# A change to a kernel

A Trainium2 kernel in raw Bass. Each change is traced through the code before it is run; then its result is given, and at the end why.

## The inputs

The reference program's inputs, by name, type and shape:

~~~text
x: float32 [6250, 128]
src: int32 [200000]
dst: int32 [200000]
edge_attr_128: float32 [200000, 128]
L0_gnn_W: float32 [128, 128]
L0_gnn_att_src: float32 [4, 32]
L0_gnn_att_dst: float32 [4, 32]
L0_gnn_bias: float32 [128]
L1_gnn_We: float32 [128, 128]
L1_gnn_be: float32 [128]
L1_gnn_W1: float32 [256, 128]
L1_gnn_b1: float32 [128]
L1_gnn_W2: float32 [128, 128]
L1_gnn_b2: float32 [128]
~~~

## The kernel

This version passes the check below. Parts that the changes do not touch are left out, as marked.

~~~python
import concourse.bass as bass
from concourse import mybir
from contextlib import ExitStack
FP32 = mybir.dt.float32
INT32 = mybir.dt.int32
BF16 = mybir.dt.bfloat16
ALU = mybir.AluOpType
ACT = mybir.ActivationFunctionType
AX = mybir.AxisListType
N = 6250
E = 200000
C = 128
# ... lines 13 to 16 left out
NP = 125
NT = N // NP
SPLIT = 112
J = 18
GE = 128 * J
NG = -(-E // GE)
# ... lines 23 to 26 left out
assert 0 < DUP < GE and NG % 2 == 1 and NG % 3 == 0 and NP * NT == N
NQ = NT // 2
assert NT % 2 == 0 and NQ % 2 == 1
X_CHUNKS = ((0, 10), (10, 30), (30, NT))
TAB_CHUNKS = 5
assert NQ % TAB_CHUNKS == 0
# ... lines 33 to 38 left out
assert NX >= N // WIN and NX % 2 == 0
DUMMY = N
TAB = C + H + 1
TW = TAB + H
ROW = 144
NK = 3
DL = H + NK * H // 2
QN = 3
QUART = J // QN
FIN = 18
MAGIC = 0x5f3759df
ST = TAB + C
NB = -(-N // 128)
WN = 7
WD = 96
KW = NB * WN
HP = 7
NPARTS = 7
PLACE = (WD - WN) * HP
OFF = KW // 2
KE = KW + KW % 2
CW = 50
LASTW = N - (NB - 1) * 128
# ... lines 62 to 67 stand in the diff
FARHI = 1 << 20
PROW = 4480
assert NB < CW and OFF <= 256 and NB % 3 == 1 and NB * 128 <= NPAD and GE == J * 128
assert NPARTS * HP == NB
Y_LOAD = (32, 35, 41, 53)
EARLY = len(Y_LOAD)
JOB0 = 39
JOBS = 45
assert JOBS % 3 == 0
# ... lines 77 to 82 stand in the diff
for _lo, _hi, _loop in SPANS:
    assert not _loop or len({(parts_of(g - 1), parts_of(g), parts_of(g + 1)) for g in range(_lo, _hi)}) == 1
def gnn_kernel(nc, x, src, dst, attr, W, att_src, att_dst, bias0, We, be, W1, b1, W2, b2, out):
    ctx = ExitStack()
    with ctx:
        def sb(name, shape, dt=FP32):
            return ctx.enter_context(nc.sbuf_tensor(name, shape, dt))
        def sem(name):
            return ctx.enter_context(nc.semaphore(name))
        def dram(name, shape, dt=FP32):
            return nc.dram_tensor(name, shape, dt, kind="Internal").ap()
        table0 = dram("table0", [N, ROW])
        table1 = dram("table1", [N, C])
        dlogit = dram("dlogit", [NPAD, DL])
        peak = dram("peak", [NPAD, H])
        sums0 = dram("sums0", [NPAD, ST])
        sums1 = dram("sums1", [NPAD, C])
# ... lines 100 to 105 left out
        def shared(shape, dt=FP32):
# ... lines 107 to 112 left out
            assert taken[0] <= PROW
# ... lines 114 to 125 left out
        assert BIGW >= NT * ST
        big = sb("big", [128, BIGW])
        V = [big[:, b * J * ROW:(b + 1) * J * ROW].rearrange("p (j c) -> p j c", c=ROW) for b in range(2)]
        o = 2 * J * ROW
        AT = [big[:, o + b * J * C:o + (b + 1) * J * C].rearrange("p (j c) -> p j c", c=C) for b in range(2)]
        o += 2 * J * C
        SEL = [big[:, o + b * SELW:o + (b + 1) * SELW].rearrange("p (j w) -> p j w", w=WIN)
# ... lines 133 to 139 left out
        assert 2 * CPAD + 960 <= 2 * SELW and 3 * CPAD <= 2 * J * ROW
# ... lines 141 to 144 left out
        assert 2 * ADW <= NT * C
# ... lines 146 to 155 left out
        assert Y1 >= ADW and Y1 + BLK + YPW + C <= NT * ROW and 2 * AEW + YPW <= NT * C
        assert EARLY * PARTW + 2 * YPW <= PROW
        def split_rows(tile, at):
            return tile[:, at:at + YPW].bitcast(BF16).rearrange("p (h c) -> p h c", c=NK * C)
        def block_rows(tile, at, parts_):
            return tile[:, at:at + parts_ * PARTW].bitcast(BF16).rearrange("p (q x) -> p q x", q=parts_)
# ... lines 162 to 171 left out
        assert T2 + ADW <= BIGW and ADW <= NT * C - YPW
# ... lines 173 to 180 left out
        assert NG * J <= J * WIN
# ... lines 182 to 212 left out
        before = sb("before", [128, NG])
# ... lines 214 to 239 left out
        wew = sb("wew", [128, C])
# ... lines 241 to 292 left out
        fhT = sb("fhT", [128, 2 * C])
# ... lines 294 to 313 left out
        finY = pa[0][:, 256:256 + C]
        ptH = pt[0][:, :].bitcast(BF16)
        pab = [pt[1][:, 0:KW], pa[1][:, 0:KW], pt[0][:, 0:KW]]
        jobP = pt[0][:, 0:NK * C]
        def chunk_bank(c):
            return pab[0 if c == J - 1 else c % 3]
        pay = [pv[0], pv[1], pt[1]]
        relP = [pt[1][:, :].bitcast(BF16), pv[1][:, :].bitcast(BF16)]
        wps = pm[:, 400:400 + H * J].rearrange("p (j c) -> p j c", c=H)
        S = {}
        def s(name):
            if name not in S:
                S[name] = sem(name)
            return S[name]
        names = """x_in0 x_in1 x_in2 idx_dst consts_in prep pool_c unit_z iota_p pad_z pad_out rank_b w_t w_tc
            beb_done stats chain ln_a ln_sq ln_b h_ready h_tr h_trc h_mm h_ev split_dd d_f pmasks shifted
            masks base_i ext ext_cols ext_mm ext_done row_z row_in row_int row_k row_w row_tr row_key col_mm
# ... lines 331 to 337 stand in the diff
        for n_ in names:
            s(n_)
        block = ctx.enter_context(nc.Block())
        def nodes(ap, width_from, width_to):
            return ap[0:N, width_from:width_to].rearrange("(p t) c -> p t c", t=NT)
        def after(eng, sm, n, lag=0):
            if isinstance(n, int) and n - lag < 0:
                return
            eng.wait_ge(sm, n + (1 - lag))
        def after_dma(eng, sm, count):
            if isinstance(count, int) and count <= 0:
                return
            eng.wait_ge(sm, count * 16)
        def pairs(eng, body, count):
            for b in range(2):
                body(b, b, 0)
            with eng.Fori(1, count) as it:
# ... lines 355 to 385 left out
        def _(sp):
# ... lines 387 to 436 left out
                         allow_slow_non_contiguous=True).then_inc(s("at_in"), 16)
            sp.dma_start(nexti[left:left + 1, RT - 1:RT], dst[end:end + 1].rearrange("(a e) -> a e", a=1))\
                .then_inc(s("at_in"), 16)
            sp.wait_ge(s("pad_z"), 1)
            pads = NPAD - N
            zero = init[:, H:H + 1]
            for ap, wd in ((dlogit, DL), (peak, H), (sums0, ST), (sums1, C)):
                rows = ap[N:NPAD, :].rearrange("(p q) c -> p (q c)", p=75)
                n_el = pads // 75 * wd
                done = 0
                while done < n_el:
                    k = min(n_el - done, ST - C - H)
                    sp.dma_start(rows[:, done:done + k], init[0:75, H:H + k]).then_inc(s("pad_out"), 16)
                    done += k
            def load_places_of(n, b, it, start):
                after_dma(sp, s(f"gat{b}"), it * J)
                sp.sem_inc(s("turn"), 1)
# ... lines 454 to 460 stand in the diff
                load_places_of(n, b, it, start)
                load_attributes(n, b, start)
            sp.sem_inc(s("y_out"), 16)
            for b in range(2):
                load_edges(b, b, 0, b * GE)
            for lo, hi in ((0, SPLIT), (SPLIT, NP)):
                sp.dma_start(nodes(sums0, C, ST)[lo:hi],
                             init[lo:hi, :].rearrange("p (a c) -> p a c", a=1).to_broadcast([hi - lo, NT, ST - C]))\
                    .then_inc(s("tab_out"), 16)
            for i in range(TAB_CHUNKS):
                sp.wait_ge(s("h_ev"), NQ // TAB_CHUNKS * (i + 1))
                ts = slice(NT // TAB_CHUNKS * i, NT // TAB_CHUNKS * (i + 1))
                for lo, hi in ((0, SPLIT), (SPLIT, NP)):
                    sp.dma_start(nodes(table0, 0, ROW)[lo:hi, ts, :], tab[lo:hi, ts, :])\
                        .then_inc(s("tab0_out"), 16)
                for lo, hi in ((0, SPLIT), (SPLIT, NP)):
                    sp.dma_start(nodes(sums0, 0, C)[lo:hi, ts, :], tab[lo:hi, ts, 0:C]).then_inc(s("tab_out"), 16)
# ... lines 478 to 486 left out
            def load_rows(n):
                after(sp, s("look"), n, 1)
                sp.dma_start(selT, rel[bass.DynSlice(n * J, J), :].rearrange("(a j) e -> a (j e)", a=1)
                             .to_broadcast([128, GE])).then_inc(s("rel_in"), 16)
# ... lines 491 to 501 left out
            def store_sums(n, base):
                after(sp, s("merged"), n)
# ... lines 504 to 512 left out
            def store_adjacency(n, b, like=0):
                head = sp.value_load(heads[0:1, bass.DynSlice(n, 1)], min_val=0, max_val=N - 1)
                sp.wait_ge(s("ab_ev"), n * J + (NEND if isinstance(n, int) and n == NG - 1 else J))
                after_dma(sp, s("adj_out"), n)
                if parts_of(like + 1):
                    sp.sem_inc(s("turn"), 1)
                    sp.wait_ge(s("aw_in"), n * 16 + (48 - JOB0 * 16))
                sp.dma_start(adj[:, :, bass.DynSlice(head, WD), :].rearrange("q l d h -> l q (d h)"), adjE[b])\
                    .then_inc(s("adj_out"), 16)
# ... lines 522 to 531 left out
            def load_job(n, like):
                parts_ = parts_of(like + 1)
                if parts_:
                    sp.wait_ge(s("adj_out"), n * 16 - 16)
                    sp.sem_inc(s("turn"), 1)
                    after(sp, s("jb_mm"), n + 1 - JOB0, 1)
                    sp.sem_inc(s("turn"), 1)
                    at = n * 128 + (128 - JOB0 * 128)
                    sp.dma_start(jobA[:, 0:parts_, :], adj[0:parts_, :, bass.DynSlice(at, 128), :]
                                 .rearrange("q l d h -> l q (d h)")).then_inc(s("aw_in"), 16)
            def store_job(n, like):
                if parts_of(like):
                    after(sp, s("jb_ev"), n - JOB0)
                    sp.sem_inc(s("turn"), 1)
                    at = n * 128 - JOB0 * 128
                    sp.dma_start(zpart[bass.DynSlice(at, 128), :], zp).then_inc(s("zp_out"), 16)
            sp.wait_ge(s("rel_c"), 3)
            sp.dma_start(rel[0:full, :].rearrange("(t r) e -> r t e", r=128), relT[:, 0:RT - 1, :])\
                .then_inc(s("rel_out"), 16)
            sp.dma_start(rel[full:NG * J, :], relT[0:NG * J - full, RT - 1, :]).then_inc(s("rel_out"), 16)
# ... lines 552 to 554 left out
            sp.wait_ge(s("rel_out"), 32)
# ... lines 556 to 558 left out
            def item(n, b, it, like):
                base = base_of(n)
                before_first = isinstance(n, int) and n == 0
                last = isinstance(n, int) and n == NG - 1
# ... lines 563 to 572 left out
                if not isinstance(n, int) or n + 2 < NG - 1:
# ... lines 574 to 576 left out
                if ahead is not None:
# ... lines 578 to 582 left out
                if ahead is not None:
# ... lines 584 to 589 left out
                if not (isinstance(n, int) and n < 2):
# ... lines 591 to 612 left out
            sp.wait_ge(s("adj_out"), 16 * NG)
# ... lines 614 to 636 left out
            def load_idx(n, b, it, start):
                sp.wait_ge(s(f"gat{b}"), (it + PAST[b]) * (16 * J))
                sp.sem_inc(s("turn"), 1)
                sp.dma_start(idx2[b][:, :], src[bass.DynSlice(start, GE)].rearrange("(p j) -> p j", j=J))\
                    .then_inc(s(f"idx{b}"), 16)
            def extra_item(n, b, it):
# ... lines 643 to 649 left out
                sp.sem_inc(s("turn"), 1)
            def sum_again(n, base):
# ... lines 652 to 656 left out
                sp.sem_inc(s("turn"), 1)
            def again_item2(n, b, it):
                load_idx(n, b, it, n * GE if not isinstance(n, int) or n < NG - 1 else LAST)
# ... lines 660 to 663 left out
            with sp.If(uncovered(sp) > 0):
# ... lines 665 to 674 left out
                sp.sem_inc(s("z_store"), 16)
# ... lines 676 to 683 left out
                sp.sem_inc(s("turn"), 1)
        @block.gpsimd
        def _(pool):
# ... lines 687 to 751 left out
            nc.gpsimd.tensor_copy(step[:, :], nexti[:, :]).then_inc(s("step_b"), 1)
            pool.wait_ge(s("step_b"), 1)
            nc.gpsimd.tensor_tensor(step[:, :], step[:, :], drowf[:, :, 0], ALU.subtract).then_inc(s("step_b"), 1)
            pool.wait_ge(s("step_b"), 2)
            pool.affine_select(out=step[:, :], in_=step[:, :], compare_op=ALU.is_ge, fill=1.0, base=NCH - 2,
                               pattern=[[-128, RT]], channel_multiplier=-1).then_inc(s("step_b"), 1)
            pool.wait_ge(s("step_b"), 3)
            bound = wcol[:, RT + 1:2 * RT + 1]
            nc.gpsimd.tensor_scalar(bound, step[:, :], -4.0, None, ALU.add).then_inc(s("step_b"), 1)
            pool.wait_ge(s("step_b"), 4)
            nc.gpsimd.tensor_tensor(bound, bound, bound, ALU.mult).then_inc(s("step_b"), 1)
            pool.wait_ge(s("step_b"), 5)
            nc.gpsimd.tensor_scalar(bound, bound, -3.0, None, ALU.add).then_inc(s("step_b"), 1)
            nc.gpsimd.tensor_scalar(step[:, :], step[:, :], float(-NB), None, ALU.mult).then_inc(s("step_b"), 1)
            pool.wait_ge(s("row_int"), 4)
            nc.gpsimd.tensor_copy(lor[:, :, :], lor[:, :, :].bitcast(INT32)).then_inc(s("row_k"), 1)
            nc.gpsimd.tensor_copy(hirow.bitcast(FP32), hirow).then_inc(s("row_k"), 1)
            nc.gpsimd.tensor_copy(srow.bitcast(FP32), srow).then_inc(s("row_k"), 1)
# ... lines 770 to 779 stand in the diff
                        .then_inc(s(f"{gat}{b}"), 16)
            pool.wait_ge(s("tab0_out"), 32 * TAB_CHUNKS)
            def item(n, b, it):
                gather(b, it, ROW, table0, idx, "gat", "idx", n)
            def extra_item(n, b, it):
                gather(b, it, ROW, table0, idx, "gat", "idx", n)
            pool.wait_ge(s("row_tr"), RT)
            groups(pool, item)
            def first_item2(n, b, it):
                pool.wait_ge(s("ay_f"), n + (NB - 1))
                gather(b, it + PAST[b], C, table1, idx2, "gat", "idx")
            with pool.If(uncovered(pool) > 0):
                extra_pairs(pool, extra_item)
                pool.wait_ge(s("tab1_out"), 64)
                pool.sem_inc(s("turn"), 1)
                for b in range(2):
                    gather(b, PAST[b], C, table1, idx2, "gat", "idx")
                with pool.Fori(1, NG // 2) as it:
# ... lines 798 to 801 left out
                pool.sem_inc(s("turn"), 1)
        @block.scalar
        def _(act):
# ... lines 805 to 819 left out
            a(wew[:, :], pt[1][:, 128:256], ACT.Copy, "w_tc")
# ... lines 821 to 830 left out
            def node0(q, b, it):
                after(act, s("h_tr"), q, 2)
                for i in range(2):
                    ins = normalise(q * 2 + i, b, i)
                ins.then_inc(s("h_ready"), 1)
# ... lines 836 to 847 left out
            for i, lo, hi, rows in ((0, 0, 8, 128), (1, 8, RT - 1, 128), (1, RT - 1, RT, NG * J - (RT - 1) * 128)):
                act.wait_ge(s("rel_tr"), i + 1)
                a(relT[0:rows, lo:hi, :], relP[i][0:rows, (lo - 8 * i) * 128:(hi - 8 * i) * 128]
                  .rearrange("p (t e) -> p t e", e=128), ACT.Copy, "rel_c")
            def normalise_window(m):
                after(act, s("nmr_f"), m)
                a(fh[:, :], fx[:, :], ACT.Relu, "h_f", scale=fy0[:, 0:1], bias=fnm[:, 0:1])
            def evacuate_window(m):
                after(act, s("ftr_f"), m)
                a(fhT[:, :], finT, ACT.Copy, "ht_f")
            def load_places(n, lo, hi):
                _, at = nc.values_load_multi_w_load_instructions(
                    offs[0:1, bass.DynSlice(n * OW + lo, hi - lo)], engines=[mybir.EngineType.Activation], min_val=0,
                    max_val=PLACE, skip_runtime_bounds_check_because="each is clipped to these bounds where it is made")
                return at
            def keep_adjacency(n, b, lo, hi):
                if isinstance(n, int) and n == NG - 1:
# ... lines 865 to 871 stand in the diff
                      chunk_bank(c).rearrange("p (q x) -> p q x", q=NPARTS), ACT.Copy, "ab_ev")
            def y_part(c, k):
                if k == 0:
                    act.wait_ge(s(f"yl{max(c, EARLY - 1)}"), 16 * (c + 1) if c < EARLY else 16)
                    a(yt[c][:, :, 0:C], yf[c], ACT.Copy, "ys0")
                else:
                    after(act, s("ysr"), c)
                    a(yt[c][:, :, C:2 * C], yf[c], ACT.Copy, "ys1")
            def item(n, b, it, like=0, is_extra=False):
                finish_before = not is_extra and not (isinstance(n, int) and n == 0)
                after(act, s("thruT_b"), n)
                if not (isinstance(n, int) and n == 0):
                    act.wait_ge(s("tails_b"), n)
                a(thruT[:, :], thruP, ACT.Copy, "thru_c")
                if finish_before:
# ... lines 887 to 894 stand in the diff
                    keep_adjacency(n, b, 0, 3)
                else:
                    after(act, s("look"), n, 1)
                    for r in range(3):
                        act.wait_ge(s("sttr"), n * 3 + (r + 1 - 3 * NG))
                        a(selT[:, r * 768:(r + 1) * 768], ptH[:, 0:768], ACT.Copy, "stcp")
                after(act, s("fd_b"), n)
                a(fold[b][:, :], fd[:, :], ACT.Exp, "fold_b")
                if finish_before:
                    normalise_window(n - 1)
                if not is_extra:
                    keep_adjacency(n, b, 3, 6)
                if like - 2 in Y_LOAD:
                    y_part(Y_LOAD.index(like - 2), 1)
                act.wait_ge(s("lks_b"), n * 5 + 5)
                a(wps, lre[:, :, :], ACT.Exp, "wp_b")
                a(V[b][:, :, C:C + H], lre[:, :, :], ACT.Exp, "w_b")
# ... lines 912 to 928 left out
            def item2(w, k, it):
                rows = LASTW if isinstance(w, int) and w == NB - 1 else 128
                after(act, s("zt_f"), w)
                a(fhT[:, 0:rows], pt[0][:, 0:rows], ACT.Relu, "zu_f", bias=b1s[:, 0:1])
# ... lines 933 to 946 left out
            with act.If(uncovered(act) > 0):
                act.sem_inc(s("stcp"), 1)
# ... lines 949 to 955 left out
        def _(pe):
# ... lines 957 to 969 left out
            def project0(q, b):
                after(pe, s("h_trc"), q)
                for i in range(2):
                    ins = nc.tensor.matmul(pv[b][0:NP, i * TW:(i + 1) * TW], hT[b][:, i, 0:NP], wcat[:, :],
                                           start=True, stop=True)
                ins.then_inc(s("h_mm"), 1)
            def node0(q, b, it):
                after(pe, s("h_ready"), q)
                after(pe, s("h_trc"), q, 2)
                for i in range(2):
                    ins = nc.tensor.transpose(pt[b][:, i * 128:i * 128 + NP], hb[b][0:NP, i, :],
                                              ident[0:NP, 0:NP])
                ins.then_inc(s("h_tr"), 1)
                if not (isinstance(q, int) and q == 0):
# ... lines 984 to 1005 left out
            for k in range(3):
                cut = min(128, KE - k * 128)
                ins = nc.tensor.transpose(iotaK[:, k * 128:k * 128 + cut], iotah[0:cut, k * 128:(k + 1) * 128],
                                          identH[0:cut, 0:cut])
            ins.then_inc(s("iota_p"), 1)
# ... lines 1011 to 1029 left out
            for i, (lo, hi) in enumerate(((0, 8), (8, RT))):
                for t in range(lo, hi):
                    cut = min(128, NG * J - t * 128)
                    ins = nc.tensor.transpose(relP[i][0:cut, (t - lo) * 128:(t - lo + 1) * 128],
                                              relv[:, t * 128:t * 128 + cut, 0], identH[:, :])
                ins.then_inc(s("rel_tr"), 1)
            pe.wait_ge(s("ext_cols"), 2)
            nc.tensor.matmul(pv[0][0:1, 256:257], wide[:, :], ones[:, 0:1], start=True, stop=True)\
                .then_inc(s("col_mm"), 1)
            pe.wait_ge(s("colr_b"), 1)
            pe.wait_ge(s("row_key"), 3 * RT)
            pe.wait_ge(s("iota_p"), 6)
            pe.wait_ge(s("ext_done"), 6)
            pe.wait_ge(s("rel_c"), 3)
            def dve_read_lookups(n):
                pe.wait_ge(s("lks_b"), n * 5 + 1)
            def transpose_window(m):
                if not (isinstance(m, int) and m == NG - 1):
                    dve_read_lookups(m + 1)
                after(pe, s("h_f"), m)
                after(pe, s("y_f"), m, 1)
                after(pe, s("merged"), m)
                nc.tensor.transpose(finT[:, 0:C], fh[:, :], ident[:, :])
                nc.tensor.transpose(finT[:, C:2 * C], state[:, TAB:ST], ident[:, :]).then_inc(s("ftr_f"), 1)
# ... lines 1054 to 1060 stand in the diff
                        pe.wait_ge(s("oh_b"), m * 9 + 3 * (c // 6 + 1))
                    if not (isinstance(m, int) and m == 0 and c < 3):
                        behind = {0: 0, J - 1: 1}.get(c, 2)
                        pe.wait_ge(s("ab_ev"), m * J + (c - behind))
                    if c == 2 and parts_of(like):
                        after(pe, s("jb_ev"), m - JOB0)
                    alone = isinstance(m, int) and m == 0 and c == 0
                    to = chunk_bank(c)
                    ins = nc.tensor.matmul(to, ohl[:, c, :], ohk[:, c, 0:KW], start=True, stop=alone)
                    if not alone:
                        ins = nc.tensor.matmul(to.rearrange("p (q x) -> p q x", q=NPARTS)[:, :, 0:HP],
# ... lines 1072 to 1078 stand in the diff
                if lo >= hi:
                    return
                if lo == 0:
                    if isinstance(n, int):
                        pe.wait_ge(s("ys2"), parts_of(like))
                    pe.wait_ge(s("aw_in"), n * 16 + (16 - JOB0 * 16))
                    pe.wait_ge(s("ab_ev"), n * J - (J - 15))
                for i in range(lo, hi):
                    q, h = divmod(i, HP)
                    ins = nc.tensor.matmul(jobP, jobT[:, q, :, h], yt[q][:, h, :], start=(i == 0),
                                           stop=(i == total - 1))
                if hi == total:
                    ins.then_inc(s("jb_mm"), 1)
            def item(n, b, it, like=0, is_extra=False):
                finish_before = not is_extra and not (isinstance(n, int) and n == 0)
                def attribute_sums(lo, hi):
                    for j in range(lo, hi):
                        ins = nc.tensor.matmul(sumA[b], SEL[b][:, j, :], AT[b][:, j, :],
                                               start=(j == 0), stop=(j == J - 1))
                    return ins
# ... lines 1099 to 1111 left out
                if is_extra:
                    for r in range(3):
                        pe.wait_ge(s("stcp"), n * 3 + (r + 1 - 3 * NG))
                        for q in range(6):
                            ins = nc.tensor.transpose(ptH[:, q * 128:(q + 1) * 128], selH[:, 6 * r + q, :],
                                                      identH[:, :])
                        ins.then_inc(s("sttr"), 1)
# ... lines 1119 to 1121 left out
                for j in range(J):
                    ins = nc.tensor.matmul(mg, selH[:, j, :], peaks[:, j, :], start=(j == 0), stop=(j == J - 1))
                ins.then_inc(s("mg_b"), 1)
                if not is_extra:
                    adjacency(n, 0, 3, like)
                after(pe, s("selc_b"), n)
                pe.wait_ge(s(f"attr{b}"), it * 16 + 16)
                after(pe, s("merged"), n, 2)
                attribute_sums(0, 3)
                pe.wait_ge(s("sh_b"), n * 5 + 5)
                if is_extra:
                    pe.wait_ge(s("stcp"), n * 3 + (4 - 3 * NG))
                else:
                    after(pe, s("selt_b"), n)
                for j in range(J):
                    ins = nc.tensor.matmul(lk[:, j, :], selT[:, j * 128:(j + 1) * 128], parts[b],
                                           start=True, stop=True)
# ... lines 1139 to 1145 stand in the diff
                    adjacency(n, 6, 9)
                after(pe, s("w_b"), n)
                for q in range(QN):
                    if q == QN - 1 and finish_before:
                        project_window(n - 1)
                    pe.wait_ge(s("vw_b"), n * QN + (q + 1))
# ... lines 1152 to 1158 stand in the diff
            adjacency(NG - 1, 15, 18)
            transpose_window(NG - 1)
            project_window(NG - 1)
            def project1(t, b):
                pe.wait_ge(s("h_trc"), t + (NQ + 1))
                nc.tensor.matmul(pv[b][0:NP, 0:C], hT[b][:, 0, 0:NP], w1a[:, :], start=True, stop=False)
                nc.tensor.matmul(pv[b][0:NP, 0:C], hT[b][:, 1, 0:NP], wew[:, :], start=False, stop=True)\
                    .then_inc(s("h_mm"), 1)
            def node1(t, b, it):
                after(pe, s("y_ready"), t)
                n = t + NQ
                pe.wait_ge(s("h_ready"), n + 1)
                pe.wait_ge(s("h_trc"), n - 1)
                nc.tensor.transpose(pt[b][:, 0:NP], hb[b][0:NP, 0, :], ident[0:NP, 0:NP])
                nc.tensor.transpose(pt[b][:, 128:128 + NP], hb[b][0:NP, 1, :], ident[0:NP, 0:NP])\
                    .then_inc(s("h_tr"), 1)
                if not (isinstance(t, int) and t == 0):
                    project1(t - 1, 1 - b)
            def transpose_z(w, k):
                rows = LASTW if isinstance(w, int) and w == NB - 1 else 128
# ... lines 1179 to 1181 left out
            def project_z(w):
                rows = LASTW if isinstance(w, int) and w == NB - 1 else 128
                after(pe, s("zu_f"), w)
                after(pe, s("zo_f"), w, 1)
                nc.tensor.matmul(pa[0][0:rows, 0:C], fhT[:, 0:rows], w2s[:, :], start=True, stop=True)\
                    .then_inc(s("zy_f"), 1)
            def item2(w):
# ... lines 1189 to 1194 left out
                for i in range(total):
# ... lines 1196 to 1203 left out
                    ins = nc.tensor.matmul(pay[k][0:rows, 0:NK * C], winT[k][:, q, 0:rows, h], yt[q][:, h, :],
                                           start=(i == 0), stop=(i == total - 1))
                ins.then_inc(s("ay_f"), 1)
# ... lines 1207 to 1210 left out
            def again_item2(n, b, it):
                after(pe, s("mo_f"), n)
                pe.wait_ge(s(f"gat{b}"), (it + PAST[b]) * (16 * J) + 16 * J)
                if not (isinstance(n, int) and n < 2):
                    pe.wait_ge(s("z_add"), n + (NB - 1))
                for j in range(J):
                    ins = nc.tensor.matmul(pv[b][:, 0:C], SEL[b][:, j, :], V[b][:, j, 0:C],
                                           start=(j == 0), stop=(j == J - 1))
                ins.then_inc(s("ay_f"), 1)
# ... lines 1220 to 1235 left out
        def _(dve):
            v = nc.vector
            count = [0]
            def link(ins):
                count[0] += 1
                ins.then_inc(s("chain"), 1)
# ... lines 1242 to 1280 left out
            def node0(q, b, it):
                after(dve, s("h_tr"), q)
                v.tensor_copy(hT[b][:, :, 0:NP], transposed(b)).then_inc(s("h_trc"), 1)
                if not (isinstance(q, int) and q == 0):
# ... lines 1285 to 1337 left out
            def estep(ins):
                ins.then_inc(s("ext"), 1)
# ... lines 1340 to 1345 left out
            assert 1 << shift_by == WIN
# ... lines 1347 to 1394 left out
            for c, at in enumerate(Y_LOAD):
                estep(v.tensor_scalar(extw[0:1, JOBS + c:JOBS + c + 1], firsts[0:1, at - 2:at - 1], -1.0,
# ... lines 1397 to 1406 left out
            def equal(to, count, width, pairs_):
                v_in = iotaK[:, 0:width].rearrange("p (a w e) -> p a w e", a=1, e=2)\
                    .to_broadcast([128, count, width // 2, 2])
                at = pairs_.rearrange("p (j a e) -> p j a e", a=1, e=2).to_broadcast([128, count, width // 2, 2])
                return v.tensor_tensor(to.rearrange("p j (w e) -> p j w e", e=2), v_in, at, ALU.is_equal)
            def select(n, b, extra_group=None):
                after(dve, s("mg_b"), n, 1)
                after(dve, s("selc_b"), n, 1)
                if extra_group is None:
                    at = drp[:, bass.DynSlice(n, 1), :].rearrange("p a j -> p (a j)")
                else:
                    v.tensor_scalar(drxp[b][:, :].rearrange("p (j e) -> p j e", e=2),
                                    dd[:, bass.DynSlice(extra_group, 1), :].rearrange("p a (j e) -> p (a j) e", e=1)
                                    .to_broadcast([128, J, 2]), exto[:, bass.DynSlice(n - NG, 1)], None,
                                    ALU.subtract).then_inc(s("drx_b"), 1)
                    dve.wait_ge(s("drx_b"), n - (NG - 1))
                    at = drxp[b][:, :]
# ... lines 1424 to 1430 stand in the diff
                equal(ohk[:, js, :], 6, KE, keyp[:, at]).then_inc(s("oh_b"), 1)
                equal(ohc[:, js, :], 6, CW, keycp[:, at]).then_inc(s("oh_b"), 1)
            def split(n, k, full, rest, part, name):
                dve.wait_ge(s(name), n * 5 + (k + 1))
                if k == 0:
                    ins = v.tensor_copy(part[0], full)
                elif k == 1:
                    ins = v.tensor_tensor(rest, full, part[0], ALU.subtract)
                elif k == 2:
                    ins = v.tensor_copy(part[1], rest)
                else:
                    ins = v.tensor_tensor(part[2], rest, part[1], ALU.subtract)
                ins.then_inc(s(name), 1)
            def split_peaks(n, k):
                split(n, k, pkf[:, :, :], pkr[:, :, :], [peaks[:, :, i * H:(i + 1) * H] for i in range(NK)], "pk_b")
            def split_shift(n, b, k):
                split(n, k, node[b][:, SH:SH + H], shr[:, :],
                      [parts[b][:, (NK + i) * H:(NK + i + 1) * H] for i in range(NK)], "sh_b")
            def rescale_state(n, b):
                dve.wait_ge(s("s_load"), n * 16 + 16)
                after(dve, s("fold_b"), n)
                st4 = state[:, 0:C].rearrange("p (h f) -> p h f", f=F)
                v.tensor_tensor(st4, st4, fold[b][:, :].rearrange("p (h a) -> p h a", a=1)
                                .to_broadcast([128, H, F]), ALU.mult).then_inc(s("ms_b"), 1)
# ... lines 1455 to 1461 stand in the diff
                dve.wait_ge(s("fin"), m * FIN + k)
            def finish_weights(m):
                after(dve, s("merged"), m)
                v.reciprocal(frd[:, :], state[:, C:C + H]).then_inc(s("fin"), 1)
                after(dve, s("y_f"), m, 1)
                v.tensor_copy(fdeg[:, :], state[:, TAB - 1:TAB]).then_inc(s("fin"), 1)
            def finish_mean(m):
                done(m, 2)
                v.tensor_tensor(fo[:, :].rearrange("p (h f) -> p h f", f=F),
                                state[:, 0:C].rearrange("p (h f) -> p h f", f=F),
                                frd[:, :].rearrange("p (h a) -> p h a", a=1).to_broadcast([128, H, F]), ALU.mult)\
                    .then_inc(s("fin"), 1)
            def finish_bias(m):
                done(m, 3)
                v.tensor_tensor(fo[:, :], fo[:, :], b0s[:, :], ALU.add).then_inc(s("fin"), 1)
            def finish_residual(m):
                done(m, 4)
# ... lines 1479 to 1487 left out
            def finish_variance(m):
                done(m, 5)
                dve.sem_inc(s("turn"), 1)
# ... lines 1491 to 1497 left out
                                ALU.arith_shift_right).then_inc(s("fin"), 1)
            def finish_guess(m):
                done(m, 8)
                v.tensor_scalar(fy0[:, :].bitcast(INT32), fy1[:, :].bitcast(INT32), -1.0, float(MAGIC),
                                ALU.mult, ALU.add).then_inc(s("fin"), 1)
            def newton_square(m, r):
                done(m, 9 + 3 * r)
                v.scalar_tensor_tensor(out=fy1[:, :], in0=fy0[:, :], scalar=fve[:, 0:1], in1=fy0[:, :],
                                       op0=ALU.mult, op1=ALU.mult).then_inc(s("fin"), 1)
            def newton_factor(m, r):
                done(m, 10 + 3 * r)
                v.tensor_scalar(fy1[:, :], fy1[:, :], -0.5, 1.5, ALU.mult, ALU.add).then_inc(s("fin"), 1)
            def newton_step(m, r):
                done(m, 11 + 3 * r)
                v.tensor_tensor(fy0[:, :], fy0[:, :], fy1[:, :], ALU.mult).then_inc(s("fin"), 1)
            def finish_shift(m):
                done(m, 18)
# ... lines 1515 to 1521 stand in the diff
            def y_part(c, k):
                if k == 0:
                    after(dve, s("ys0"), c)
                    v.tensor_tensor(yf[c], yf[c], yt[c][:, :, 0:C], ALU.subtract).then_inc(s("ysr"), 1)
                else:
                    after(dve, s("ys1"), c)
                    v.tensor_tensor(yt[c][:, :, 2 * C:3 * C], yf[c], yt[c][:, :, C:2 * C], ALU.subtract)\
                        .then_inc(s("ys2"), 1)
            def keep_job(n, like):
                if parts_of(like):
                    after(dve, s("jb_mm"), n - JOB0)
                    after_dma(dve, s("zp_out"), n - JOB0)
                    v.tensor_reduce(zp, jobP.rearrange("p (k c) -> p c k", k=NK), AX.X, ALU.add)\
                        .then_inc(s("jb_ev"), 1)
            def item(n, b, it, like=0, g=None):
                is_extra = g is not None
                first = is_extra or (isinstance(n, int) and n == 0)
                m = None if first else n - 1
                def between(step, *more):
                    if m is not None:
# ... lines 1542 to 1559 left out
                if m is not None:
# ... lines 1561 to 1565 left out
                if m is not None:
                    add_sums(m, 1 - b)
                if not (is_extra or (isinstance(n, int) and n < 2)):
# ... lines 1569 to 1594 left out
                if not is_extra:
                    dve.wait_ge(s("rel_in"), n * 16 + 16)
                    v.tensor_scalar(selT, selT, ranko[:, 0:1], None, ALU.is_equal).then_inc(s("selt_b"), 1)
# ... lines 1598 to 1620 left out
                v.scalar_tensor_tensor(out=node[b][:, SH:SH + 2 * H], in0=nu[:, :], scalar=SLOPE, in1=nu[:, :],
                                       op0=ALU.mult, op1=ALU.max).then_inc(s("sh_b"), 1)
# ... lines 1623 to 1630 left out
                v.tensor_tensor(fd[:, :], node[b][:, SH + H:SH + 2 * H], node[b][:, SH:SH + H], ALU.subtract)\
                    .then_inc(s("fd_b"), 1)
# ... lines 1633 to 1636 left out
                after(dve, s("look"), n)
                v.tensor_reduce(lks[:, :, :].rearrange("p j (g h) -> p (j g) h", h=H),
                                lk.rearrange("p j (g k h) -> p (j g) h k", k=NK, h=H), AX.X, ALU.add)\
                    .then_inc(s("lks_b"), 1)
                dve.wait_ge(s("lks_b"), n * 5 + 1)
                v.tensor_tensor(lin[:, :, :], V[b][:, :, C:C + H], lks[:, :, 0:H], ALU.add).then_inc(s("lks_b"), 1)
                dve.wait_ge(s("lks_b"), n * 5 + 2)
                v.scalar_tensor_tensor(out=lre[:, :, :], in0=lin[:, :, :], scalar=SLOPE, in1=lin[:, :, :],
                                       op0=ALU.mult, op1=ALU.max).then_inc(s("lks_b"), 1)
                dve.wait_ge(s("lks_b"), n * 5 + 3)
                v.tensor_tensor(lin[:, :, :], lre[:, :, :], lks[:, :, H:2 * H], ALU.subtract)\
                    .then_inc(s("lks_b"), 1)
                dve.wait_ge(s("lks_b"), n * 5 + 4)
                v.tensor_scalar(lre[:, :, :], lin[:, :, :], 0.0, None, ALU.min).then_inc(s("lks_b"), 1)
                after(dve, s("wp_b"), n)
                for q in range(QN):
                    js = slice(q * QUART, (q + 1) * QUART)
                    v4 = V[b][:, js, 0:C].rearrange("p j (h f) -> p j h f", f=F)
                    v.tensor_tensor(v4, v4, wps[:, js, :].rearrange("p j (h a) -> p j h a", a=1)
                                    .to_broadcast([128, QUART, H, F]), ALU.mult).then_inc(s("vw_b"), 1)
                if not is_extra:
                    edge_marks(n, 2)
                    if not (isinstance(n, int) and n == NG - 1):
# ... lines 1660 to 1689 left out
            def add_residual(w):
                rows = LASTW if isinstance(w, int) and w == NB - 1 else 128
# ... lines 1692 to 1695 left out
            def item2(w, k, it):
                rows = LASTW if isinstance(w, int) and w == NB - 1 else 128
                if not (isinstance(w, int) and w == 0):
                    add_residual(w - 1)
                has_job = not isinstance(w, int) or w < JOBS
# ... lines 1701 to 1718 left out
            def again_item2(n, b, it, g=None):
                if not (isinstance(n, int) and n < 2):
                    dve.wait_ge(s("ay_f"), n + (NB - 1))
                first = firsts[:, bass.DynSlice(n, 1)] if g is None else extb[:, bass.DynSlice(n - NG, 1)]
                v.tensor_scalar(drx[b][:, :], dd[:, bass.DynSlice(n if g is None else g, 1), :]
                                .rearrange("p a j -> p (a j)"), first, None, ALU.subtract).then_inc(s("l_f"), 1)
                after(dve, s("l_f"), n + NB)
                at = drx[b][:, :].rearrange("p (j c) -> p j c", c=1)
                v.tensor_tensor(SEL[b], iotaf[:, :].rearrange("p (a w) -> p a w", a=1).to_broadcast([128, J, WIN]),
                                at.to_broadcast([128, J, WIN]), ALU.is_equal).then_inc(s("mo_f"), 1)
# ... lines 1729 to 1735 left out
            with dve.If(uncovered(dve) > 0):
# ... lines 1737 to 1754 left out
                def node1(t, b, it):
                    dve.wait_ge(s("h_tr"), t + (NQ + 1))
                    v.tensor_copy(hT[b][:, :, 0:NP], transposed(b)).then_inc(s("h_trc"), 1)
                    if not (isinstance(t, int) and t == 0):
# ... lines 1759 to 1790 left out
~~~

## The check

Each version is built for the chip and then run in the instruction-level simulator with its race detector on. The run must end, and the outputs must be finite and agree with the reference within bounds. A version can fail by a data race, a semaphore race, a deadlock, NaN or inf, wrong values, a read of memory that it has not written, or a refusal by the build. The simulator fills memory that was never written with NaN and refuses most reads of bytes that still belong to an earlier tile.

## Change 1, to the kernel above

~~~diff
--- before.py
+++ after.py
@@ -62,6 +62,7 @@
 NCH = -(-E // 128)
 NEND = NCH - (NG - 1) * J
 OW = J + 2
+assert J % 3 == 0 and NEND % 3 == 0
 RT = -(-NCH // 128)
 CPAD = RT * 128
 assert (RT - 1) * 128 < NG * J <= CPAD <= GE and RT <= 16
@@ -77,6 +78,9 @@
 SPANS = ((0, 2, False), (2, 32, True), (32, 46, False), (46, 52, True), (52, 58, False), (58, 82, True),
          (82, NG, False))
 FILL = (10, 14)
+TOLD = tuple(c for c in range(J) if c % 3 == 2 or c == J - 2)
+def told(c):
+    return sum(1 for at in TOLD if at < c - 1) + 1
 def parts_of(g):
     return sum(1 for at in Y_LOAD if g >= at + 3) if JOB0 <= g < JOB0 + JOBS else 0
 assert all(lo % 2 == 0 and (not loop or hi % 2 == 0) for lo, hi, loop in SPANS)
@@ -331,7 +335,7 @@
             at_in offs_b step_b colr_b dl tab0_out peak_out tab_out turn idx0 idx1 gat0 gat1
             attr0 attr1 st_load m_store s_load s_store xw_load sel_b drx_b selc_b thru4_b thruT_b
             thru_c cont_b log_b pre1_b tailT_b tails_b cback_b carry_b pre2_b pkl_b pk_b mg_b mgs_b mnew_b nu_b
-            sh_b fd_b fold_b sttr stcp look lks_b w_b wp_b vw_b am_b vm_b ms_b merged rel_tr rel_c rel_out rel_in selt_b oh_b ab_mm ab_ev adj_out
+            sh_b fd_b fold_b sttr stcp look lks_b w_b wp_b vw_b vm_b ms_b merged rel_tr rel_c rel_out rel_in selt_b oh_b ab_mm ab_ev adj_out
             fin x1_f nmr_f h_f ftr_f ht_f ym_f y_f xb_f xb_out y_out sum_in y_ready tab1_done tab1_out
             yl3 ys0 ysr ys1 ys2 adj0 adj1 adj2 mo_f ay_f l_f z_load z_add z_store xr_load zt_f
             zu_f zy_f zo_f z_out zc_r zc_t zc_u zc_m zc_o b2add yl4 yl5 yl6 aw_in jb_mm jb_ev zp_out zp_load zp_add""".split()
@@ -454,7 +458,7 @@
                 sp.dma_start(idx[b][:, :], src[bass.DynSlice(start, GE)].rearrange("(p j) -> p j", j=J))\
                     .then_inc(s(f"idx{b}"), 16)
             def load_attributes(n, b, start):
-                after(sp, s("am_b"), n, 2)
+                after(sp, s("vm_b"), n, 2)
                 sp.dma_start(AT[b], attr[bass.DynSlice(start, GE), :].rearrange("(p j) c -> p j c", j=J))\
                     .then_inc(s(f"attr{b}"), 16)
             def load_edges(n, b, it, start):
@@ -770,10 +774,10 @@
             def gather(b, it, rows, table, index, gat, ix, n=None):
                 pool.wait_ge(s(f"{ix}{b}"), it * 16 + 16)
                 pool.sem_inc(s("turn"), 1)
+                if n is not None and not (isinstance(n, int) and n < 2):
+                    pool.wait_ge(s("vm_b"), n - 1)
+                    pool.sem_inc(s("turn"), 1)
                 for j in range(J):
-                    if n is not None and j % QUART == 0 and not (isinstance(n, int) and n < 2):
-                        pool.wait_ge(s("vm_b"), n * QN + (j // QUART + 1 - 2 * QN))
-                        pool.sem_inc(s("turn"), 1)
                     pool.indirect_dma_start(
                         out=V[b][:, j, 0:rows], out_offset=None, in_=table,
                         in_offset=bass.IndirectOffsetOnAxis(ap=index[b][:, j:j + 1], axis=0))\
@@ -865,7 +869,8 @@
                     hi = min(hi, NEND)
                 at = load_places(n, lo, hi) if lo < hi else []
                 for c in range(lo, hi):
-                    act.wait_ge(s("ab_mm"), n * J + (c + 1))
+                    if c == lo or told(c + 1) > told(c):
+                        act.wait_ge(s("ab_mm"), n * len(TOLD) + told(c + 1))
                     if not (isinstance(n, int) and n == 0 and c == 0):
                         act.wait_ge(s("ab_ev"), n * J + c)
                     a(adjE[b][:, :, bass.DynSlice(at[c - lo], WN * HP)],
@@ -887,8 +892,7 @@
                     keep_adjacency(n - 1, 1 - b, 15, 18)
                 after(act, s("sel_b"), n)
                 if not (isinstance(n, int) and n < 2):
-                    act.wait_ge(s("vm_b"), n * QN - QN)
-                after(act, s("am_b"), n, 2)
+                    act.wait_ge(s("vm_b"), n - 1)
                 a(SEL[b], selH, ACT.Copy, "selc_b")
                 if not is_extra:
                     after_dma(act, s("adj_out"), n - 1)
@@ -1054,7 +1058,9 @@
             def project_window(m):
                 after(pe, s("ht_f"), m)
                 nc.tensor.matmul(finY, fhT[:, 0:C], w1a[:, :], start=True, stop=False)
-                nc.tensor.matmul(finY, fhT[:, C:2 * C], wew[:, :], start=False, stop=True).then_inc(s("ym_f"), 1)
+                ins = nc.tensor.matmul(finY, fhT[:, C:2 * C], wew[:, :], start=False, stop=True)
+                if isinstance(m, int) and m == NG - 1:
+                    ins.then_inc(s("ym_f"), 1)
             def adjacency(m, lo, hi, like=0):
                 for c in range(lo, min(hi, NEND) if isinstance(m, int) and m == NG - 1 else hi):
                     if c % 3 == 0:
@@ -1072,7 +1078,8 @@
                                                ohl[:, (c - 1) % J, :],
                                                ohc[:, (c - 1) % J, 0:NB].rearrange("p (q x) -> p q x", q=NPARTS),
                                                start=False, stop=True)
-                    ins.then_inc(s("ab_mm"), 1)
+                    if c in TOLD:
+                        ins.then_inc(s("ab_mm"), 1)
             def job(n, like, lo, hi):
                 total = HP * parts_of(like)
                 hi = min(hi, total)
@@ -1139,7 +1146,7 @@
                 ins.then_inc(s("look"), 1)
                 if not is_extra:
                     adjacency(n, 3, 6)
-                attribute_sums(3, J).then_inc(s("am_b"), 1)
+                attribute_sums(3, J)
                 if finish_before:
                     transpose_window(n - 1)
                 if not is_extra:
@@ -1152,7 +1159,7 @@
                     for j in range(q * QUART, (q + 1) * QUART):
                         ins = nc.tensor.matmul(sumV[b], SEL[b][:, j, :], V[b][:, j, 0:TAB],
                                                start=(j == 0), stop=(j == J - 1))
-                    ins.then_inc(s("vm_b"), 1)
+                ins.then_inc(s("vm_b"), 1)
                 if not is_extra:
                     adjacency(n, 9, 15)
             stage(pe, item)
@@ -1424,7 +1431,7 @@
                 equal(selH, J, WIN, at).then_inc(s("sel_b"), 1)
             def edge_marks(n, t):
                 if not (isinstance(n, int) and n == 0):
-                    dve.wait_ge(s("ab_mm"), n * J + (6 * t + 7 - J))
+                    dve.wait_ge(s("ab_mm"), n * len(TOLD) + ((1, told(7), told(13))[(t + 1) % 3] - (t < 2) * len(TOLD)))
                 js = slice(6 * t, 6 * t + 6)
                 at = bass.DynSlice(n * (2 * J) + 12 * t, 12)
                 equal(ohl[:, js, :], 6, 128, lop[:, at]).then_inc(s("oh_b"), 1)
@@ -1455,7 +1462,7 @@
                 v.tensor_tensor(state[:, C:C + H], state[:, C:C + H], fold[b][:, :], ALU.mult)\
                     .then_inc(s("ms_b"), 1)
             def add_sums(n, b):
-                dve.wait_ge(s("vm_b"), n * QN + QN)
+                after(dve, s("vm_b"), n)
                 dve.wait_ge(s("ms_b"), n * 2 + 2)
                 v.tensor_tensor(state[:, :], state[:, :], pv[b][:, 0:ST], ALU.add).then_inc(s("merged"), 1)
             def done(m, k):
@@ -1515,7 +1522,10 @@
                 v.scalar_tensor_tensor(out=fnm[:, :], in0=fmv[:, 0:1], scalar=-1.0, in1=fy0[:, :],
                                        op0=ALU.mult, op1=ALU.mult).then_inc(s("nmr_f"), 1)
             def finish_projection(m):
-                after(dve, s("ym_f"), m)
+                if isinstance(m, int) and m == NG - 1:
+                    dve.wait_ge(s("ym_f"), 1)
+                else:
+                    dve.wait_ge(s("vm_b"), m + 2)
                 dve.wait_ge(s("y_out"), m * 16 + 16)
                 v.scalar_tensor_tensor(out=fy[:, :], in0=bew[:, :], scalar=fdeg[:, 0:1], in1=finY,
                                        op0=ALU.mult, op1=ALU.add).then_inc(s("y_f"), 1)
~~~

### Trace

1. Hunks in order.
- Asserts: J % 3 and NEND % 3.
- TOLD and told(c) are new constants.
- `am_b` leaves the names.
- `load_attributes` waits on `vm_b`, lag 2 (buffer AT[b]).
- `gather` takes one `vm_b` wait per group (V[b]).
- `keep_adjacency` waits on `ab_mm` in the new count (banks pt[1], pa[1], pt[0]).
- ACT's SEL[b] copy waits on `vm_b` n - 1 and drops `am_b`.
- `project_window` increments `ym_f` only for NG - 1 (finY in pa[0]).
- `adjacency` increments `ab_mm` only for c in TOLD.
- `attribute_sums` drops its increment.
- `vm_b` goes up once per group.
- `edge_marks` waits in the new count (ohl, ohk, ohc).
- `add_sums` waits `after(vm_b, n)`.
- `finish_projection` waits on `vm_b` m + 2, or `ym_f` 1 for the last.

2. Constants. GE = 2304, NG = 87, NCH = 1563, NEND = 1563 - 86*18 = 15. Both asserts hold. TOLD = (2, 5, 8, 11, 14, 16, 17), seven increments for a full group. Group 86 issues chunks 0..14 and makes five. Every base n*7 with n up to 86 counts only full groups before n, so group 86's short count shifts no later base in the printed lines.

3. Does told(c + 1) name an increment that covers chunk c? It is the number of told chunks below c, plus one, so the first told chunk at or after c. c = 0: 1, chunk 2. c = 3: 2, chunk 5. c = 12: 5, chunk 14. c = 15 and 16: 6, chunk 16. c = 17: 7, chunk 17. The wait is skipped only if told(c + 1) == told(c), when the wait at c - 1 or earlier in the same call had the same value; `c == lo` restores it at each call. The Trainium skill's tensor engine page says matmuls complete in program order, so a later chunk's increment covers chunk c.

4. Do delayed evacuations lock PE? Chunk c waits `ab_ev >= m*18 + c - 2`, with 0 behind for c = 0 and 1 behind for 17. Chunk 0 wants all of m - 1 evacuated and chunk 2 wants m*18, so evacuating 0 may wait for chunk 2. Chunk 3 wants evacuation 0, released by chunk 2; chunk 5 wants 0..2, the same release. Chunks 12, 13 and 14 want evacuations 9, 10 and 11, released by chunk 11. Chunk 15 wants 12, released by 14. Chunk 16 wants 13. Chunk 17 shares pt[1] with 15 and wants `ab_ev` m*18 + 16; evacuating 15 needs chunk 16, which is why 16 is in TOLD. Without it this would be a cycle; with it the chain moves.

5. PE's printed batches are 0-3, 3-6, 6-9, 9-15 and, for the last group, a call 15-18. Each boundary at a multiple of three has its told chunk inside the same batch, so ACT never waits across a PE wait that it did not already meet at the batch's last chunk. Chunk 2 waits `jb_ev` when a job exists; ACT formerly evacuated 0 and 1 before that, but it blocked at c = 2 in the same call, and outside ACT the only printed waits for exactly those two counts are those of PE chunks 3 and 4. Group 86: evacuating 12 asks 86*7 + 5, reached at chunk 14; PE's `adjacency(NG - 1, 15, 18)` is range(15, 15).

6. `edge_marks`. The block t is read by chunks 6t..6t+5 and, through (c - 1) % J, by chunk 6t + 6. t = 0: (n - 1)*7 + told(7) = 3, chunk 8, past chunk 6. t = 1: told(13) = 5, chunk 14, past 12. t = 2: index 0 gives 1 and `(t < 2)` is false, so n*7 + 1, chunk 2 of group n, past chunk 0, which reads ohl[17]. With n = 1, t = 0 the value is 3. Safe against overwriting.
Could the later release block DVE? `edge_marks(n, 2)` follows the vw_b loop; chunk 2 stands before `look` on PE, already needed by that loop. Chunk 8 of n needs evacuations through 5, which ACT does before `w_b`. Chunk 14 against chunk 12 adds only evacuations 10 and 11, which chunk 11 releases. The places of the other two calls are left out.

7. `vm_b`. PE increments after q = 2, where `ins` is the last sumV matmul of group n, so vm_b = k means groups 0..k-1 are finished. Gather for n = 2 waits 1, group 0, the earlier owner of V[0]; for n = 86 it waits 85, group 84. Extras continue at n = 87: 86, group 85. Waiting for group n - 2 whole instead of by quarter cannot cycle, since that group uses gathers already issued. ACT's SEL[b] copy: old 3(n - 1) and new n - 1 both mean group n - 2. The dropped `am_b` was for attribute sums, which read SEL[b] earlier on PE in the same item, so `vm_b` covers them. `add_sums` waits n + 1: right.

8. `load_attributes`: n = 0, 1 skip; n = 2 waits 1. AT[b] is last read by `attribute_sums(3, J)` of n - 2, before that group's `vm_b`. The race closes. The wait is later, however: between `am_b` and `vm_b` of a group lie merged(n - 1), h_f(n - 1), w_b and vw_b. If SP placed this load ahead of something DVE needs there, such as the `s_load` for merged(n - 1), the queue would lock. SP's item body (563 to 612) is left out except for its conditions, so this stays open as the change's main exposure.

9. `finish_projection`. For m < 86 the wait is m + 2, group m + 1 complete. In item n = m + 1, PE runs `project_window(n - 1)` at q == 2 before the q = 2 matmuls, so finY is complete. Can DVE wait before it has fed them? The old `ym_f` for m already came after PE's wait for vw_b q = 1 of the same item. DVE's printed loop emits its three vw_b multiplies with nothing between, so an old call that could pass stood after the whole loop. PE's q = 2 matmuls then need only the third vw_b. For m = 85 the value is 87, which group 86 gives. For m = 86 PE's call is `project_window(NG - 1)` with an int and raises `ym_f` to 1. `project_window`'s next overwriting of finY stays guarded by `after(pe, y_f, m, 1)` in `transpose_window`.

10. Semaphore hygiene: `ab_mm`, `vm_b` and `ym_f` are incremented only by PE in the printed lines, one queue in order. Every printed `am_b` use is gone. No operand, shape or memory size changes, so no new engine rule is touched.

11. Weighing. Each changed wait is equal to or stronger than the old one, so races and wrong data are unlikely; only a hang is left, through hidden SP order or a hidden user of an old count. The riskiest new access is the finY read under `vm_b` m + 2, closed by `project_window(n - 1)` standing before the q = 2 matmuls. The forecast is a pass, with deadlock as the leading alternative.

Verdict before the run: it passes the check (chance of passing: 85 in 100).

### Result

The version passed the check. It also gave the right result on a Trainium2 chip.

## Why change 1 passed

A near version deadlocked:

~~~text
DeadlockException: Deadlock detected!
simulate(): machine quiescent with 12 timeline(s) still parked — deadlock:
  Core 0: PE waits for ACT, ACT waits for PE.
  The program has branches, so an instruction said to be still to come may never run.
  Core 0: PE is stuck at I-13651 (Matmult, kernel.py:1072): ab_ev (Sem204) is 15 and must be >= 16. ACT I-6462 (Activation, kernel.py:808) would add 1, but comes 2 instructions after I-6457, where ACT is stuck; 575 more instructions would add to it.
[cut]
~~~

From that version to this one (the hunks that bear on the fault; 8 others are left out):

~~~diff
--- before.py
+++ after.py
@@ -79,5 +79,7 @@
          (82, NG, False))
 FILL = (10, 14)
-TRI = J // 3
+TOLD = tuple(c for c in range(J) if c % 3 == 2 or c == J - 2)
+def told(c):
+    return sum(1 for at in TOLD if at < c - 1) + 1
 def parts_of(g):
     return sum(1 for at in Y_LOAD if g >= at + 3) if JOB0 <= g < JOB0 + JOBS else 0
@@ -868,6 +870,6 @@
                 at = load_places(n, lo, hi) if lo < hi else []
                 for c in range(lo, hi):
-                    if c % 3 == 0:
-                        act.wait_ge(s("ab_mm"), n * TRI + (c // 3 + 1))
+                    if c == lo or told(c + 1) > told(c):
+                        act.wait_ge(s("ab_mm"), n * len(TOLD) + told(c + 1))
                     if not (isinstance(n, int) and n == 0 and c == 0):
                         act.wait_ge(s("ab_ev"), n * J + c)
@@ -1076,5 +1079,5 @@
                                                ohc[:, (c - 1) % J, 0:NB].rearrange("p (q x) -> p q x", q=NPARTS),
                                                start=False, stop=True)
-                    if c % 3 == 2:
+                    if c in TOLD:
                         ins.then_inc(s("ab_mm"), 1)
             def job(n, like, lo, hi):
~~~

Likeliest to break is the ring formed when ACT may evacuate a chunk only after a later chunk's matmul. PE allows two chunks of slack for most chunks, but `behind = {0: 0, J - 1: 1}.get(c, 2)` gives chunk 17 only one, because `chunk_bank` puts it in `pt[1]`, the bank of chunk 15. It needs `ab_ev` at `m * J + 16`, that is, chunk 15 evacuated.

The near version raised `ab_mm` only for `c % 3 == 2`, and ACT asked `n * TRI + (c // 3 + 1)`. For chunk 15 of group 0 that is 6, which only chunk 17 gives. The message shows PE at a Matmult with `ab_ev` 15 and needing 16: m = 0, c = 17. ACT's blocking wait is not named; likely it is that one.

Here `TOLD` adds `c == J - 2`. `told(16)` is 6, now raised by chunk 16, which needs only `ab_ev` 14 in group 0. ACT then evacuates 15 and 16, and PE issues 17. ACT's own wait for chunk 17 is `told(18)` = 7. The other chunks have two chunks of slack or stand at the start of a triple, so the triple before frees them. In-order completion of matmuls, from the Trainium skill's tensor engine page, lets one increment cover the earlier chunks. The deciding rule, two engines waiting on each other, is in the code and confirmed by the message.

The trace in hindsight. The forecast was right. Step 4 decided it: it recounted chunk 17's demand of m*18 + 16, its bank shared with 15, and said that without 16 in `TOLD` there "would be a cycle", which the near run shows.

The seven told chunks, the five of group 86, the `edge_marks` values and the `vm_b` counts recount as written.

Step 8 rested on SP's left-out item body, step 6 on two unseen `edge_marks` calls, and step 9 inferred where `finish_projection` is called. The pass settles all three as far as a hang goes. Step 11's leading alternative, a hang through hidden SP order, did not occur.

To carry over. When several completion increments are thinned to one per batch, check for each producer wait that the consumer progress it demands is released by an increment issued before that wait; look first at the item whose buffer rotation leaves less slack than the rest, as chunk `J - 1` does here.
